# A change to a kernel

A Trainium2 kernel in raw Bass. Each change is traced through the code before it is run; then its result is given, and at the end why.

## The inputs

From the reference program:

~~~python
kernel_name = 'mk_gnn_preln_d4_gnn_r8_d1b04e'
~~~

The reference program's inputs, by name, type and shape:

~~~text
x: float32 [6250, 96]
src: int32 [206250]
dst: int32 [206250]
edge_attr_32: float32 [206250, 32]
edge_attr_96: float32 [206250, 96]
L0_gnn_W1: float32 [96, 192]
L0_gnn_b1: float32 [192]
L0_gnn_W2: float32 [192, 96]
L0_gnn_b2: float32 [96]
L0_gnn_eps: float32 [1]
L1_gnn_We: float32 [32, 96]
L1_gnn_be: float32 [96]
L1_gnn_W1: float32 [96, 96]
L1_gnn_b1: float32 [96]
L1_gnn_W2: float32 [96, 96]
L1_gnn_b2: float32 [96]
L1_gnn_gamma: float32 [96]
L1_gnn_beta: float32 [96]
L2_gnn_W_in: float32 [96, 96]
L2_gnn_b_in: float32 [96]
L2_gnn_gcn_W: float32 [3, 96, 96]
L2_gnn_gcn_b: float32 [3, 96]
L2_gnn_W_out: float32 [96, 96]
L2_gnn_b_out: float32 [96]
L3_gnn_W: float32 [3, 96, 96]
L3_gnn_att_src: float32 [3, 4, 24]
L3_gnn_att_dst: float32 [3, 4, 24]
L3_gnn_bias: float32 [3, 96]
~~~

## The kernel

This version passes the check below. Parts that the changes do not touch are left out, as marked.

~~~python
import concourse.bass as bass
from concourse import mybir
from contextlib import ExitStack
def gnn_kernel(nc, x, src, dst, edge_attr_32, edge_attr_96, L0_W1, L0_b1, L0_W2, L0_b2, L0_eps,
               L1_We, L1_be, L1_W1, L1_b1, L1_W2, L1_b2, L1_gamma, L1_beta,
               L2_W_in, L2_b_in, L2_gcn_W, L2_gcn_b, L2_W_out, L2_b_out,
               L3_W, L3_att_src, L3_att_dst, L3_bias, out):
    f32, i32, bf16, f16 = mybir.dt.float32, mybir.dt.int32, mybir.dt.bfloat16, mybir.dt.float16
    ALU, ACT, AX = mybir.AluOpType, mybir.ActivationFunctionType, mybir.AxisListType
    DVE, PE, SP, ACTE = (mybir.EngineType.DVE, mybir.EngineType.PE, mybir.EngineType.SP,
                         mybir.EngineType.Activation)
    ds = bass.ds
    P = 128
    N, D = x.shape
    E = src.shape[0]
    DE = edge_attr_32.shape[1]
    LAYERS, HEADS, C = L3_att_src.shape
    WT = D + HEADS
    NB = -(-N // P)
    Q = 4
    NG = -(-NB // Q)
    NBP = NG * Q
# ... lines 23 to 32 left out
    BATCHES = TILES // BT
# ... lines 34 to 42 left out
    KC = -(-STEPS // P)
    WIDE = Q * P
# ... lines 45 to 59 left out
    assert NG % 2 == 1 and NBP - NB == Q - 1 and PAIR_STEPS % RING == 0 and NB < SRCS - SORTED // WIDE and NB * P + EP <= NG * WIDE
# ... lines 61 to 63 left out
    with ctx:
        def sb(name, shape, dt=f32):
            return ctx.enter_context(nc.sbuf_tensor("sb_" + name, shape, dt))
        def sem(name):
            return ctx.enter_context(nc.semaphore(name))
        def dram(name, shape, dt):
            return nc.dram_tensor(name, shape, dt, kind="Internal").ap()
        table = dram("feature_table", [NBP * P, D], f32)
        gat_table = dram("attention_table", [NBP * P, WT], f32)
# ... lines 73 to 75 left out
        X = sb("X", [P, NBP, D])
        H = sb("H", [P, NBP, D])
        ACC = sb("ACC", [P, NBP, WT])
        CUT = sb("CUT", [P, BATCHES, P + 1], bf16)
# ... lines 80 to 86 left out
        HOT = sb("HOT", [P, 8, U, P])
        G = sb("G", [P, 8, U, WT])
# ... lines 89 to 93 left out
        scales = sb("scales", [P, HEADS])
        cut_now = sb("cut_now", [P, P + 1], bf16)
        lone = sb("lone", [P, 8])
        iota_row = sb("iota_row", [P, P])
# ... lines 98 to 104 stand in the diff
        DD = sb("DD", [P, NBP, HEADS])
        DDP = sb("DDP", [P, NBP, PARTS, HEADS], bf16)
        dinv = sb("dinv", [P, NBP])
        stat = sb("stat", [P, 2, NBP])
# ... lines 109 to 111 left out
        fronts_of = sb("fronts_of", [P, NBP])
        block_starts = DD[:, :, 0]
# ... lines 114 to 116 left out
        H_flat = H[:, :, :].rearrange("p b d -> p (b d)")
        ACC_flat = ACC[:, :, :].rearrange("p b d -> p (b d)")
        G_flat = G[:, :, :, :].rearrange("p s k d -> p (s k d)")
        HOT_flat = HOT[:, :, :, :].rearrange("p s k n -> p (s k n)")
# ... lines 121 to 124 left out
        zb, zT, hid = (a.rearrange("p (q a) -> p q a", q=2) for a in (
            HOT_flat[:, 7 * U * P:8 * U * P], EA_flat[:, 0:1024], G_flat[:, 8 * U * WT - 1024:8 * U * WT]))
# ... lines 127 to 130 left out
        row_parts = HOT_flat[:, 0:NB * PARTS * D // 2].bitcast(bf16).rearrange("p (s t d) -> p s t d", s=NB, t=PARTS)
        assert RING * ROWS_OF_STRIP * WIDE // 2 <= 8 * U * WT - 1024 and NB * PARTS * D // 2 <= 7 * U * P
# ... lines 133 to 139 left out
        keys = [G_flat[:, spare:spare + SORTED], HOT_flat[:, 3 * STEPS:3 * STEPS + SORTED]]
# ... lines 141 to 143 left out
        assert SORTED <= STEPS and spare + SORTED <= 3 * STEPS and 3 * STEPS + SORTED // 2 <= 8 * U * WT
        assert max(UN * U * WT, CHASE_RING * ROWS_OF_STRIP * WIDE // 2) <= spare
# ... lines 146 to 152 left out
        REL_neg = [HOT_flat[:, 3 * U * P:3 * U * P + TILES], H_flat[:, U * P:U * P + TILES]]
        begins, ends, chained = (H_flat[:, n * STEPS:(n + 1) * STEPS] for n in range(3))
        starts = HOT_flat[:, 0:STEPS]
        by_tile = HOT_flat[:, STEPS:STEPS + TILES].rearrange("p (b t) -> p b t", t=BT)
        by_tile16 = HOT_flat[:, 2 * STEPS:3 * STEPS].bitcast(bf16)[:, 0:TILES].rearrange("p (b t) -> p b t", t=BT)
        lane_of = HOT_flat[:, 4 * STEPS:4 * STEPS + P // BT * P].rearrange("p (q l) -> p q l", l=P)
        iota_k = H_flat[:, STEPS:2 * STEPS]
        dst_i = HOT_flat[0:EP, 0:EF].bitcast(i32)
        dst_block = HOT_flat[0:EP, EF:2 * EF].bitcast(bf16)[:, 0:EF]
        upper = HOT_flat[0:NB, 2 * EF:2 * EF + P][:, 0:NB]
        step_of = HOT_flat[0:NB, 2 * EF + P:2 * EF + 2 * P][:, 0:NB]
        edge_dv = HOT_flat[0:NB, 2 * EF + 2 * P:2 * EF + 3 * P]
        cnt = HOT_flat[:, 2 * EF + 3 * P:2 * EF + 3 * P + NB + 1]
        assert 2 * EF + 4 * P <= 3 * STEPS and NB < P
        less = ACC_flat[0:EP, 0:EF].bitcast(bf16)[:, 0:EF]
        ACCF = ACC[:, :, 0:D]
# ... lines 169 to 171 left out
        sums = [ctx.enter_context(nc.psum_tensor(f"sums{j}", [P, 2, 512], f32)) for j in range(2)]
        psA, psB, psC, psD = (ctx.enter_context(nc.psum_tensor(f"ps{c}", [P, 512], f32)) for c in "ABCD")
        def row(n):
            return ROWS[:, n:n + 1, :]
# ... lines 176 to 182 stand in the diff
        slots_ready, scattered, landed = sem("slots_ready"), [sem(f"scattered{n}") for n in range(2)], sem("landed")
        keys_sorted, keys_turned, due_ready = sem("keys_sorted"), sem("keys_turned"), sem("due_ready")
        parts_ready = sem("parts_ready")
        iota_done, consts_done = sem("iota_done"), sem("consts_done")
# ... lines 187 to 189 left out
        chain = sem("chain")
# ... lines 191 to 196 left out
        cuts_product, cuts_copied = sem("cuts_product"), sem("cuts_copied")
        CUTS = [(q, c) for q in range(P // BT) for c in range(0, KC, 4)]
        result_ready, out_done = sem("result_ready"), sem("out_done")
        NAMES = ["idx_ready", "attr_in0", "attr_in1", "hot_built", "rows_ready",
                 "seg_done", "acc_step", "ea_flipped", "ea_lifted", "ea_product", "summed",
                 "apart_made", "hot_read", "st_ready", "d_product", "d_copied",
# ... lines 203 to 209 stand in the diff
            "sums_made", "sums_taken", "front_made", "front_taken")} | {n: 1 for n in (
            "lifted", "taken", "hid_ready", "ea_lifted", "summed", "st_ready", "d_product",
            "d_copied", "hot_built")}
        LANE_STEPS, LANE_ASKS = 22, 5
# ... lines 214 to 226 left out
        dense = {n: NG for n in ("prepared", "staged", "flipped", "lifted", "made", "taken")}
        MOVES = {
# ... lines 229 to 231 left out
            "spread": spread,
            "chase": chase,
            "attend": segment | {"idx_ready": BATCHES, "rows_ready": GROUPS, "lane_step": LANE_STEPS * BATCHES,
                                 "lane_ask": LANE_ASKS * BATCHES, "lane_reply": LANE_ASKS * BATCHES,
# ... lines 236 to 242 stand in the diff
            "mlp1": dense | {"hid_product": NG, "hid_ready": NG},
            "mlp2": dense | {"hid_product": 2 * NG, "hid_ready": 2 * NG},
        }
        PLAN = [("L0", "sum_attr"), ("L0sum", "chase"), ("L0mlp", "mlp2"), ("L1", "sum_relu"),
                ("L1mlp", "mlp1"), ("in", "dense")]
        for l in range(LAYERS):
# ... lines 249 to 255 stand in the diff
        def in_pairs(engine, body):
            with engine.Fori(0, NG // 2) as pair:
                body(2 * pair, 0)
                body(2 * pair + 1, 1)
            body(NG - 1, 0)
        GATHERED = {name: [sem(f"gathered{slot}_{name}") for slot in range(UN if kind != "attend" else 8)]
                    for name, kind in PLAN if "idx_ready" in MOVES[kind]}
        class Stage:
            def __init__(self, name):
                n = [a for a, _ in PLAN].index(name)
                self.base = {s: START.get(s, 0) + sum(MOVES[k].get(s, 0) for _, k in PLAN[:n]) for s in NAMES}
                self.gathered = GATHERED.get(name)
                self.end = {s: self.base[s] + MOVES[PLAN[n][1]].get(s, 0) for s in NAMES}
        def freed(t, slots):
            return t.base["seg_done"] - slots
        def firsts(k, n, engine):
            return nc.values_load_multi_w_load_instructions(
                EB[32:33, ds(k, n)], engines=(engine,), min_val=0, max_val=E - P,
                skip_runtime_bounds_check_because="the plan clips them")[1]
        def blocks(k, n, engine):
            return nc.values_load_multi_w_load_instructions(
                EB[64:65, ds(k, n)], engines=(engine,), min_val=0, max_val=NB - 1,
# ... lines 278 to 284 left out
        def _(sp):
            for to, of in ((src_rows, src), (dst_rows, dst)):
                sp.dma_start(to[0:ET - 1, :], of[0:(ET - 1) * P].rearrange("(r e) -> r e", e=P)).then_inc(rows_in, 16)
            sp.dma_start(src_rows[ET - 1:ET, :], src[E - P:E].unsqueeze(0)).then_inc(rows_in, 16)
            sp.dma_start(dst_rows[ET - 1:ET, P - REM:P], dst[E - REM:E].unsqueeze(0)).then_inc(rows_in, 16)
            with nc.allow_non_contiguous_dma(reason="one number, repeated"):
                sp.dma_start(dst_rows[ET - 1, 0:P - REM].unsqueeze(1),
# ... lines 292 to 294 left out
            sp.dma_start(X[:, 0:FULL, :], x[0:FULL * P, :].rearrange("(b p) d -> p b d", p=P)).then_inc(x_in, 16)
            sp.wait_ge(consts_done, 2)
            sp.dma_start(X[0:REST, FULL, :], x[FULL * P:N, :]).then_inc(x_in, 16)
            vectors = [(R_L0B2, L0_b2), (R_BE, L1_be), (R_L1B2, L1_b2), (R_GAMMA, L1_gamma),
                       (R_BETA, L1_beta), (R_BIN, L2_b_in), (R_BOUT, L2_b_out)]
            for n, v in vectors:
                sp.dma_start(ROWS[:, n, :], v.partition_broadcast(P)).then_inc(const_in, 16)
            for n, m in [(R_GCNB, L2_gcn_b), (R_GATB, L3_bias),
                         (R_ASRC, L3_att_src.rearrange("l h c -> l (h c)")),
                         (R_ADST, L3_att_dst.rearrange("l h c -> l (h c)"))]:
                sp.dma_start(ROWS[:, n:n + LAYERS, :], m.partition_broadcast(P)).then_inc(const_in, 16)
# ... lines 306 to 309 left out
            sp.dma_start(WTS[:, W_L0A:W_L0B + 1, :], L0_W1.rearrange("k (q n) -> k q n", q=2)).then_inc(weights_in, 16)
            sp.dma_start(WTS[:, W_L0C:W_L0D + 1, :], L0_W2.rearrange("(q k) n -> k q n", q=2)).then_inc(weights_in, 16)
            sp.dma_start(WTS[:, W_L11, :], L1_W1).then_inc(weights_in, 16)
            sp.dma_start(WTS[:, W_L12, :], L1_W2).then_inc(weights_in, 16)
# ... lines 314 to 320 stand in the diff
            def store_table(to, of):
                tables[0] += 1
                sp.wait_ge(table_ready, tables[0])
                sp.dma_start(to.rearrange("(b p) d -> p b d", p=P), of).then_inc(table_stored, 16)
            def store_groups(t, to, of):
                by_block = to.rearrange("(b p) d -> p b d", p=P)
                with sp.Fori(0, NG) as g:
                    sp.wait_ge(SEM["taken"], g + (t.base["taken"] + 1))
                    sp.dma_start(by_block[:, ds(Q * g, Q), :], of[:, ds(Q * g, Q), :]).then_inc(table_stored, 16)
            def load_attrs(t, attr, width, freed):
                at, name = t.base[freed], SEM[freed]
                for half in range(2):
                    e = firsts(half * U, U, SP)
                    for n in range(U):
                        sp.dma_start(EA[:, half, n * width:(n + 1) * width],
                                     attr[ds(e[n], P), :]).then_inc(SEM[f"attr_in{half}"], 16)
                with sp.Fori(1, ITERS) as it:
                    e = firsts(2 * U * it, 2 * U, SP)
                    for half in range(2):
                        sp.wait_ge(name, 2 * it + (at + half - 1))
                        for n in range(U):
                            sp.dma_start(EA[:, half, n * width:(n + 1) * width],
                                         attr[ds(e[half * U + n], P), :]).then_inc(SEM[f"attr_in{half}"], 16)
            def load_tiles(t, attr):
                with sp.Fori(0, ROUNDS) as it:
                    for half in range(2):
                        e = firsts(UN * U * it + 2 * U * half, 2 * U, SP)
                        for j in range(2 * half, 2 * half + 2):
                            sp.wait_ge(SEM["seg_done"], UN * it + (freed(t, UN) + j + 1))
                            for n in range(U):
                                sp.dma_start(G[:, j, n, 0:D], attr[ds(e[j % 2 * U + n], P), :])\
                                  .then_inc(SEM[f"tile_in{j}"], 16)
            def chase_strips(t):
                def load(b, columns):
                    for k in range(STRIPS):
                        n = min(ROWS_OF_STRIP, NB - ROWS_OF_STRIP * k)
                        sp.wait_ge(SEM["strip_read"], STRIPS * b + (t.base["strip_read"] + k + 1 - CHASE_RING))
                        sp.dma_start(chase_ring[:, k % CHASE_RING, 0:n, 0:columns],
                                     counts[ds(b, 1), :, ROWS_OF_STRIP * k:ROWS_OF_STRIP * k + n, 0:columns].squeeze(0))\
                          .then_inc(SEM[f"strip_in{k % CHASE_RING}"], 16)
                sp.wait_ge(due_ready, 1)
                with sp.Fori(0, NG // 2) as pair:
                    for half in range(2):
                        sp.wait_ge(landed, nc.sync.value_load(due[0:1, ds(2 * pair + half, 1)], min_val=1, max_val=LANDINGS))
# ... lines 365 to 390 left out
            for l in range(LAYERS):
                sp.wait_ge(SEM["taken"], Stage(f"gcn{l}").base["taken"] + 1)
# ... lines 393 to 396 left out
            sp.dma_start(out[0:FULL * P, :].rearrange("(b p) d -> p b d", p=P), X[:, 0:FULL, :]).then_inc(out_done, 16)
            sp.dma_start(out[FULL * P:N, :], X[0:REST, FULL, :]).then_inc(out_done, 16)
            sp.wait_ge(out_done, 32)
        @block.gpsimd
        def _(pool):
# ... lines 402 to 419 left out
            def row_of(to, index, rows, landed):
                pool.indirect_dma_start(to, None, rows, bass.IndirectOffsetOnAxis(ap=index, axis=0)).then_inc(landed, 16)
# ... lines 422 to 442 left out
            def stage_blocks(t, z):
                def stage(g, half):
                    pool.wait_ge(SEM["prepared"], g + (t.base["prepared"] + 1))
                    pool.wait_ge(SEM["flipped"], g + (t.base["flipped"] - 1))
                    pool.tensor_copy(zb[:, half, 0:Q * D].rearrange("p (b d) -> p b d", b=Q),
                                     z[:, ds(Q * g, Q), 0:D]).then_inc(SEM["staged"], 1)
# ... lines 449 to 451 left out
            every_count = counts.rearrange("g p s n -> (g p s n)").unsqueeze(1)
# ... lines 453 to 465 left out
            stage_blocks(Stage("L0mlp"), ACC)
            stored(0)
            sums_of(Stage("L1"))
            stage_blocks(Stage("L1mlp"), ACC)
            stage_blocks(Stage("in"), H)
            for l in range(LAYERS):
                stage_blocks(Stage(f"gcn{l}"), H)
            stage_blocks(Stage("out"), H)
            for l in range(LAYERS):
                stage_blocks(Stage(f"gat{l}"), H)
                stored(1 + l)
                attention_rows(Stage(f"attend{l}"))
        @block.scalar
        def _(act):
            act.wait_ge(zeros_ready, 1)
            for g in range(NG):
                width = WIDE if g < NG - 1 else 2 * P
                act.dma_start(counts[g, :, 0:NB, 0:width],
                              zeros[:, 0:width].unsqueeze(1).broadcast_to([P, NB, width])).then_inc(zeroed, 16)
            roots = [0]
            def root(to, of):
# ... lines 487 to 497 stand in the diff
                    act.wait_ge(SEM["flipped"], g + (t.base["flipped"] + 1))
                    nc.scalar.activation(zT[0:D, half, :], psA[0:D, :], ACT.Copy).then_inc(SEM["lifted"], 1)
                    for q in range(halves):
                        act.wait_ge(SEM["hid_product"], halves * g + (t.base["hid_product"] + q + 1))
                        nc.scalar.activation(hid[0:D, q, :], (psB, psC)[q][0:D, :], ACT.Relu,
                                             bias=BCOL[:, bias + q:bias + q + 1]).then_inc(SEM["hid_ready"], 1)
                in_pairs(act, copy)
            for n, (q, c) in enumerate(CUTS):
                act.wait_ge(cuts_product, n + 1)
                to = CUT[:, 4 * c + q:min(4 * (c + 4), BATCHES):4, 0:P]
                nc.scalar.activation(to, (psA, psB, psC, psD)[n % 4][:, 0:to.shape[1] * P].rearrange("p (b e) -> p b e", e=P),
                                     ACT.Copy, scale=-BIG).then_inc(cuts_copied, 1)
            def hot_of(t, to, k, n, slots, place=0):
                act.wait_ge(SEM["seg_done"], n + (freed(t, slots) + 1))
                act.wait_ge(SEM["hot_built"], n + t.base["hot_built"])
                for c in range(U):
                    last = nc.scalar.activation(apart[place][:, c, :], iota_row[:, :], ACT.Abs,
                                                bias=REL_neg[place][:, ds(k + c, 1)])
                last.then_inc(SEM["apart_made"], 1)
                act.wait_ge(SEM["apart_made"], n + (t.base["apart_made"] + 1))
                nc.scalar.activation(HOT[:, to, :, :], apart[place], ACT.Relu, bias=1.0, scale=-1.0)\
# ... lines 519 to 529 left out
            def lift_attrs(half, at):
                act.wait_ge(SEM["ea_flipped"], at)
                half %= 2
                nc.scalar.activation(EA[:, half, U * DE:U * DE + 2 * P], psA[:, 0:2 * P], ACT.Copy)\
                  .then_inc(SEM["ea_lifted"], 1)
            def relu(half, at):
                act.wait_ge(SEM["summed"], at)
                nc.scalar.activation(G[:, half, :, 0:D], G[:, half, :, 0:D], ACT.Relu).then_inc(SEM["rows_ready"], 1)
# ... lines 538 to 550 left out
            root(HOT[:, 0, 1, 0:D], HOT[:, 0, 1, 0:D])
            for name in ["in"] + [f"gcn{l}" for l in range(LAYERS)] + ["out"]:
                if name == "in":
                    root(stat[:, 1, :], stat[:, 0, :])
# ... lines 555 to 561 stand in the diff
                    act.wait_ge(SEM["d_product"], 8 * it + (t.base["d_product"] + n))
                    nc.scalar.activation(ST[:, 0:4, :], psA[:, :].rearrange("p (a b) -> p a b", a=4), ACT.Copy)
                    nc.scalar.activation(ST[:, 4:8, :], psB[:, :].rearrange("p (a b) -> p a b", a=4), ACT.Copy)\
                      .then_inc(SEM["st_ready"], 1)
                    act.wait_ge(SEM["d_product"], 8 * it + (t.base["d_product"] + n + 1))
                    part = U * PARTS * HEADS
                    nc.scalar.activation(DL[:, slot // BG, slot % BG * part:(slot % BG + 1) * part],
                                         psC[:, 0:part], ACT.Copy).then_inc(SEM["d_copied"], 1)
                def exps(half, it):
                    act.wait_ge(SEM["exponent"], 4 * it + (t.base["exponent"] + 2 * half + 1))
                    nc.scalar.activation(WB[:, :, :], SB3, ACT.Exp)
                    nc.scalar.activation(G[:, BG * half:BG * (half + 1), :, D:WT].rearrange("p s k h -> p (s k) h"),
# ... lines 574 to 601 left out
        def _(pe):
# ... lines 603 to 610 left out
            for c in range(CHUNKS):
                part, to = slice(c * P, (c + 1) * P), slice(c % 4 * P, (c % 4 + 1) * P)
# ... lines 613 to 617 left out
            nc.tensor.matmul(psA[0:NB, 0:1], cnt[0:EP, 0:NB], ones[0:EP, 0:1], start=True, stop=True)
            give(nc.tensor.matmul(psA[0:NB, 1:2], cnt[0:EP, 1:NB + 1], ones[0:EP, 0:1], start=True, stop=True))
            pe.wait_ge(setup_operand, 2)
            give(nc.tensor.matmul(psA[0:NB, 2:3], upper[:, :], plan[0:NB, 3:4], start=True, stop=True))
            pe.wait_ge(setup_operand, 3)
            give(nc.tensor.matmul(psA[0:NB, 3:4], step_of[:, :], plan[0:NB, 5:6], start=True, stop=True))
            pe.wait_ge(setup_operand, 4)
            quarter = STEPS // 4
            for c in range(4):
                part = ind[0:NB, c * quarter:(c + 1) * quarter]
                nc.tensor.matmul(sums[c // 2][:, c % 2, 0:quarter], edge_dv[:, :], part, start=True, stop=True)
                last = nc.tensor.matmul((psA, psB, psC, psD)[c][:, 0:quarter], ones[0:NB, :], part, start=True, stop=True)
            give(last)
            pe.wait_ge(setup_operand, 5)
            pe.wait_ge(weights_in, (8 + P // DE) * 16)
            for n, w in enumerate(TURNED):
                last = nc.tensor.transpose(psA[0:D, n * D:(n + 1) * D], WTS[:, w, :], ident[0:D, 0:D])
            give(last)
            pe.wait_ge(setup_operand, 6)
            for c in range(KC):
                part = slice(c % 4 * P, (c % 4 + 1) * P)
                nc.tensor.transpose(sums[c // 8][:, c // 4 % 2, part], win_f[0][:, c * P:(c + 1) * P], ident[:, :])
                last = nc.tensor.transpose((psA, psB, psC, psD)[c // 4][:, part], win_f[1][:, c * P:(c + 1) * P], ident[:, :])
# ... lines 641 to 647 left out
            for n, (q, c) in enumerate(CUTS):
                if n >= 4:
                    pe.wait_ge(cuts_copied, n - 3)
                width = min(4, KC - c) * P
                nc.tensor.matmul((psA, psB, psC, psD)[n % 4][:, 0:width], lane_of[:, q, :],
                                 starts[:, c * P:c * P + width], start=True, stop=True).then_inc(cuts_product, 1)
            pe.wait_ge(cuts_copied, len(CUTS))
            def flip_blocks(t, g, half):
                pe.wait_ge(SEM["staged"], g + (t.base["staged"] + 1))
                pe.wait_ge(SEM["lifted"], g + t.base["lifted"])
# ... lines 658 to 670 stand in the diff
                    for half in range(2):
                        flip_blocks(t, 2 * pair + half + 1, 1 - half)
                        product(2 * pair + half, half)
                product(NG - 1, 0)
            def mlp_stage(t, halves, w1, w2):
                def hidden(g, half):
                    pe.wait_ge(SEM["lifted"], g + (t.base["lifted"] + 1))
                    pe.wait_ge(SEM["hid_ready"], halves * g + t.base["hid_ready"])
                    for h in range(halves):
                        nc.tensor.matmul((psB, psC)[h][0:D, :], WTS[:, w1 + h, :], zT[0:D, half, :],
                                         start=True, stop=True).then_inc(SEM["hid_product"], 1)
                def product(g):
                    pe.wait_ge(SEM["hid_ready"], halves * g + (t.base["hid_ready"] + halves))
                    pe.wait_ge(SEM["taken"], g + t.base["taken"])
                    for q in range(Q):
                        for h in range(halves):
                            last = nc.tensor.matmul(psD[:, q * D:(q + 1) * D], hid[0:D, h, q * P:(q + 1) * P],
                                                    WTS[:, w2 + h, :], start=(h == 0), stop=(h == halves - 1))
                    last.then_inc(SEM["made"], 1)
# ... lines 690 to 697 left out
            def segment_group(t, it, unroll, n, hot, slot, width):
                bank = sums[n % 2]
                pe.wait_ge(SEM["acc_step"], unroll * U * it + (t.base["acc_step"] + U * (n - 1)))
                for k in range(U):
                    last = nc.tensor.matmul(bank[:, k // 4, k % 4 * width:(k % 4 + 1) * width],
                                            HOT[:, hot, k, :], G[:, slot, k, 0:width], start=True, stop=True)
                last.then_inc(SEM["seg_done"], 1)
            def tile_sums(t, width):
# ... lines 706 to 784 left out
            def attr_product(half, attr_at, g1, g0):
# ... lines 786 to 788 left out
                for q in range(2):
                    last = nc.tensor.transpose(psA[:, q * P:(q + 1) * P], EA[:, half, q * P:(q + 1) * P], ident[:, :])
# ... lines 791 to 793 left out
                for q in range(2):
                    nc.tensor.matmul((psB, psC)[q][:, 0:4 * D], EA[:, half, U * DE + q * P:U * DE + (q + 1) * P],
# ... lines 796 to 810 left out
            attr_round(ROUNDS - 1, range(UN - 1))
            relu_sum(ROUNDS - 1, UN - 1)
            mlp_stage(Stage("L1mlp"), 1, W_L11, W_L12)
            for n in range(2):
# ... lines 815 to 829 stand in the diff
                    pe.wait_ge(SEM["st_ready"], 8 * it + (t2.base["st_ready"] + n))
                    for k in range(U):
                        last = nc.tensor.transpose((psA, psB)[k // 4][:, k % 4 * P:(k % 4 + 1) * P],
                                                   HOT[:, slot, k, :], ident[:, :])
                    last.then_inc(SEM["hot_read"], 1)
                def logits(it, n):
# ... lines 836 to 839 left out
                    for k in range(U):
                        last = nc.tensor.matmul(psC[:, k * part:(k + 1) * part], ST[:, k, :],
                                                DDP[:, ds(b[k], 1), :, :].rearrange("p b s h -> p (b s h)"),
                                                start=True, stop=True)
                    last.then_inc(SEM["d_product"], 1)
                def reply(it, half, n):
                    pe.wait_ge(SEM["lane_ask"], 2 * LANE_ASKS * it + (t2.base["lane_ask"] + LANE_ASKS * half + n + 1))
                    if n == 0:
                        last = nc.tensor.transpose(psD[:, 0:P], SB[:, :], ident[:, :])
                    elif n == 1:
                        last = nc.tensor.matmul(psD[:, P:2 * P + HEADS], ones[:, :], LW[:, 2, :], start=True, stop=True)
                    elif n == 2:
                        last = nc.tensor.matmul(psD[:, P:2 * P], ones[:, :], LW[:, 2, 0:P], start=True, stop=True)
                    elif n == 3:
                        last = nc.tensor.transpose(psD[:, 2 * P:3 * P], LW[:, 0, 0:P], ident[:, :])
                    else:
                        last = nc.tensor.matmul(psD[:, 3 * P:3 * P + HEADS], HOT[0:1, BG * half, 0, :],
# ... lines 857 to 901 left out
        def _(dve):
            done = [0]
            v = nc.vector
            def link(ins):
                done[0] += 1
                ins.then_inc(chain, 1)
                dve.wait_ge(chain, done[0])
# ... lines 909 to 914 left out
            v.memset(X[:, FULL:NBP, :], 0.0).then_inc(consts_done, 1)
# ... lines 916 to 1076 left out
            def over_blocks(vec):
                return vec.broadcast_to([P, NBP, D])
# ... lines 1079 to 1122 left out
            link(v.tensor_reduce(tile_of, ident[:, :].rearrange("p (t h) -> p t h", h=HEADS), AX.X, ALU.add))
            counts = [a[:, 0:TILES].rearrange("p (b t) -> p b t", t=BT) for a in (begins, ends)]
            for n in range(2):
                link(v.tensor_tensor(by_tile, counts[n], tile_of.unsqueeze(1).broadcast_to([P, BATCHES, BT]), ALU.mult))
                link(v.tensor_reduce(own[n][:, 0:BATCHES], by_tile, AX.X, ALU.add))
# ... lines 1128 to 1138 left out
            for n, (to, order) in enumerate(((FORE[:, :, 0:P], ALU.is_lt), (AFT[:, :, :], ALU.is_gt))):
# ... lines 1140 to 1142 left out
                link(v.tensor_tensor(by_tile, counts[1 - n], own[n][:, 0:BATCHES].unsqueeze(2).broadcast_to([P, BATCHES, BT]),
                                     ALU.is_equal))
                link(v.tensor_scalar(by_tile16, by_tile, -1.0, BIG, ALU.add, ALU.mult))
                link(v.tensor_tensor(to.rearrange("p b (t h) -> p b t h", h=HEADS),
                                     by_tile16.unsqueeze(3).broadcast_to([P, BATCHES, BT, HEADS]),
                                     side16.rearrange("p (t h) -> p t h", h=HEADS).unsqueeze(1)
                                     .broadcast_to([P, BATCHES, BT, HEADS]), ALU.min))
            prior = HOT_flat[:, STEPS:STEPS + BATCHES * HEADS].rearrange("p (b h) -> p b h", h=HEADS)
            link(v.memset(prior, 0.0))
            link(v.tensor_tensor(prior[:, 1:BATCHES, :],
                                 ends[:, BT - 1:TILES - 1:BT].unsqueeze(2).broadcast_to([P, BATCHES - 1, HEADS]),
                                 own[0][:, 1:BATCHES].unsqueeze(2).broadcast_to([P, BATCHES - 1, HEADS]), ALU.is_equal))
            link(v.tensor_tensor(prior, prior, same[:, 0:HEADS].unsqueeze(1).broadcast_to([P, BATCHES, HEADS]), ALU.mult))
            link(v.tensor_scalar(FORE[:, :, P:P + HEADS], prior, -1.0, BIG, ALU.add, ALU.mult))
            dve.wait_ge(x_in, 32)
            dve.wait_ge(const_in, 14 * 16)
# ... lines 1159 to 1164 stand in the diff
                b = blocks(unroll * U * it + U * n, U, DVE)
                dve.wait_ge(SEM["seg_done"], unroll * it + (t.base["seg_done"] + n + 1))
                for k in range(U):
                    to = ACC[:, ds(b[k], 1), 0:width].squeeze(1)
                    v.tensor_tensor(to, to, sums[n % 2][:, k // 4, k % 4 * width:(k % 4 + 1) * width], ALU.add)\
                     .then_inc(SEM["acc_step"], 1)
                    dve.wait_ge(SEM["acc_step"], unroll * U * it + (t.base["acc_step"] + U * n + k + 1))
            def sum_stage(t, width, prepare, gathers=True):
                def ready(it, j):
                    if prepare:
                        prepare(it, j)
                def sources(it, pair):
                    v.tensor_copy(NOW[:, pair, 0:2 * U], IDX[:, ds(UN * U * it + 2 * U * pair, 2 * U)])\
                     .then_inc(SEM["idx_ready"], 1)
                def turn(it, slots):
                    for j in slots:
# ... lines 1181 to 1184 left out
                        add_up(t, it, UN, j, width)
                        if gathers and j % 2 and len(slots) == UN:
                            sources(it + 1, j // 2)
                for pair in range(UN // 2 if gathers else 0):
                    sources(0, pair)
                ready(0, 0)
                with dve.Fori(0, ROUNDS - 1) as it:
# ... lines 1192 to 1201 stand in the diff
                if not prepare:
                    v.memset(plan[:, 7:8], 0.0).then_inc(SEM["prepared"], NG)
                    in_pairs(dve, use_group)
                else:
                    for g in range(AHEAD):
                        prepare_group(g)
                    with dve.Fori(0, (NG - AHEAD) // 2) as pair:
                        for half in range(2):
                            prepare_group(2 * pair + half + AHEAD)
                            use_group(2 * pair + half, half)
                    for g in range(NG - AHEAD, NG):
                        use_group(g, g % 2)
                dve.wait_ge(SEM["taken"], t.end["taken"])
            banks_of = [(sums[0][:, 0], sums[0][:, 1], sums[1][:, 0], sums[1][:, 1]), (psA, psB, psC, psD)]
            def whole(bank):
                return bank[:, 0:PARTS * D].rearrange("p (t d) -> p d t", t=PARTS)
            def chase_sums(t):
                def build(g, half):
                    dve.wait_ge(SEM["front_made"], g + (t.base["front_made"] - 1))
                    v.tensor_tensor(fronts[half], iota_row[:, :].unsqueeze(1).broadcast_to([P, Q, P]),
                                    fronts_of[:, ds(Q * g, Q)].unsqueeze(2).broadcast_to([P, Q, P]), ALU.is_equal)\
                     .then_inc(SEM["front_built"], 1)
                def use(n, half, blocks_of=Q):
                    dve.wait_ge(SEM["sums_made"], n + (t.base["sums_made"] + 1))
                    dve.wait_ge(SEM["sums_taken"], n + t.base["sums_taken"])
                    for q in range(blocks_of):
                        last = v.tensor_reduce(parted[:, q, :], whole(banks_of[half][q]), AX.X, ALU.add)
                    last.then_inc(SEM["sums_added"], 1)
                    dve.wait_ge(SEM["sums_added"], n + (t.base["sums_added"] + 1))
                    to = ACC[:, ds(Q * n, blocks_of), 0:D]
                    v.tensor_tensor(to, to, parted[:, 0:blocks_of, :], ALU.add).then_inc(SEM["sums_taken"], 1)
                def add_front(g, half, blocks_of=Q):
                    dve.wait_ge(SEM["front_made"], g + (t.base["front_made"] + 1))
                    to = ACC[:, ds(Q * g, blocks_of), 0:D]
                    v.tensor_tensor(to, to, (psC, psD)[half][:, 0:blocks_of * D].rearrange("p (b d) -> p b d", d=D), ALU.add)\
# ... lines 1237 to 1259 left out
            def take_sums(t):
# ... lines 1261 to 1265 left out
                def use(n, half, g, blocks_of=Q):
                    dve.wait_ge(SEM["sums_made"], n + (t.base["sums_made"] + 1))
                    dve.wait_ge(SEM["sums_taken"], n + t.base["sums_taken"])
                    for q in range(blocks_of):
                        last = v.tensor_reduce(parted[:, q, :], whole(banks_of[1 - half][q]), AX.X, ALU.add)
                    last.then_inc(SEM["sums_added"], 1)
                    dve.wait_ge(SEM["sums_added"], n + (t.base["sums_added"] + 1))
                    to = ACC[:, ds(Q * g, blocks_of), 0:D]
                    v.tensor_tensor(to, to, parted[:, 0:blocks_of, :], ALU.add).then_inc(SEM["sums_taken"], 1)
# ... lines 1275 to 1305 left out
            take(Stage("L0mlp"), lambda g, p: v.tensor_tensor(X[:, ds(Q * g, Q), :], p, X[:, ds(Q * g, Q), :], ALU.add),
                 banks=(psD, psD))
# ... lines 1308 to 1327 left out
            v.tensor_reduce(hot0, by_feature, AX.X, ALU.add).then_inc(feature_sums, 1)
# ... lines 1329 to 1333 left out
            v.tensor_reduce(hot1, ACC[:, 0:NB, 0:D].rearrange("p b d -> p d b"), AX.X, ALU.add).then_inc(feature_sums, 1)
# ... lines 1335 to 1344 left out
            take(Stage("in"), lambda g, p: v.tensor_tensor(
                H[:, ds(Q * g, Q), :], p, row(R_BIN).broadcast_to([P, Q, D]), ALU.add))
            def prepare_hop(l, t):
                def prepare(g):
                    part = ds(Q * g, Q)
                    into, agg = H[:, part, :], ACC[:, part, 0:D]
                    if l == 0:
                        return v.tensor_scalar(into, into, 0.0, None, ALU.max)
                    def hop_step(ins, n):
                        ins.then_inc(SEM["hop_step"], 1)
                        dve.wait_ge(SEM["hop_step"], 2 * g + (t.base["hop_step"] + n))
                    hop_step(v.tensor_tensor(agg, agg, dinv[:, part].unsqueeze(2).broadcast_to([P, Q, D]), ALU.mult), 1)
                    hop_step(v.tensor_tensor(agg, agg, row(R_GCNB + l - 1).broadcast_to([P, Q, D]), ALU.add), 2)
                    return v.scalar_tensor_tensor(into, agg, 0.0, into, ALU.max, ALU.add)
                return prepare
            for l in range(LAYERS):
                t = Stage(f"gcn{l}")
                def part_step(ins, g, n):
                    ins.then_inc(SEM["part_step"], 1)
                    dve.wait_ge(SEM["part_step"], PARTED * g + (t.base["part_step"] + n))
                def split(g, p):
                    blocks_of = NB - Q * g if isinstance(g, int) and g == NG - 1 else Q
                    part, rest = ds(Q * g, blocks_of), parted[:, 0:blocks_of, :]
                    row = ACC[:, part, 0:D]
                    part_step(v.tensor_tensor(ACC[:, ds(Q * g, Q), 0:D], p,
                                              dinv[:, ds(Q * g, Q)].unsqueeze(2).broadcast_to([P, Q, D]), ALU.mult), g, 1)
                    part_step(v.tensor_copy(row_parts[:, part, 0, :], row), g, 2)
                    part_step(v.tensor_tensor(rest, row, row_parts[:, part, 0, :], ALU.subtract), g, 3)
                    part_step(v.tensor_copy(row_parts[:, part, 1, :], rest), g, 4)
                    return v.tensor_tensor(row_parts[:, part, 2, :], rest, row_parts[:, part, 1, :], ALU.subtract)
                take(t, split, prepare=prepare_hop(l, t))
                take_sums(Stage(f"gcnsum{l}"))
            link(v.tensor_tensor(X[:, :, :], X[:, :, :], over_blocks(row(R_BOUT)), ALU.add))
            t = Stage("out")
            take(t, lambda g, p: v.tensor_tensor(X[:, ds(Q * g, Q), :], p, X[:, ds(Q * g, Q), :], ALU.add),
                 prepare=prepare_hop(LAYERS, t))
            normalise()
            for l in range(LAYERS):
# ... lines 1383 to 1399 stand in the diff
                        link(v.tensor_tensor(DD[:, :, :], DD[:, :, :], DDP[:, :, s, :], ALU.subtract))
                dve.wait_ge(table_stored, STORED[1 + l])
                v.tensor_scalar(REL_neg[1], REL[:, 0:TILES], -1.0, None, ALU.mult).then_inc(rel_ready, 1)
                def sources(it, half):
                    v.tensor_copy(NOW[:, half, :], IDX[:, ds(2 * BT * it + BT * half, BT)])\
# ... lines 1405 to 1407 left out
                link(v.memset(ACC[:, :, :], 0.0))
                link(v.memset(lone[:, :], -BIG))
                t = Stage(f"attend{l}")
                leaky = lambda to, of: v.scalar_tensor_tensor(to, of, SLOPE, of, ALU.mult, ALU.max)
# ... lines 1412 to 1428 left out
                def head(it, half, adds):
# ... lines 1430 to 1434 left out
                    ask_lane(v.tensor_tensor(SB3, G[:, BG * half:BG * (half + 1), :, D:WT].rearrange("p s k h -> p (s k) h"),
                                             OUT[:, ds(BT * batch_no, BT)].unsqueeze(2).broadcast_to([P, BT, HEADS]),
                                             ALU.add))
                    step(v.tensor_copy(cut_now[:, :], CUT[:, ds(batch_no, 1), :].squeeze(1)))
# ... lines 1439 to 1517 left out
                class Adds:
                    def __init__(self, it, half):
                        self.it, self.half, self.tile, self.blocks = it, half, 0, None
                    def __call__(self, n):
                        for k in range(self.tile, self.tile + n):
# ... lines 1523 to 1531 left out
                            to = ACC[:, ds(self.blocks[k % U], 1), :].squeeze(1)
                            v.tensor_tensor(to, to, sums[group % 2][:, k % U // 4, k % 4 * WT:(k % 4 + 1) * WT], ALU.add)\
# ... lines 1534 to 1551 left out
                    batch(it, 0)
                    batch(it, 1)
                batch(BATCHES // 2 - 1, 0, last=True)
                batch(BATCHES // 2 - 1, 1, more=False, last=True)
# ... lines 1556 to 1567 stand in the diff
        "L1_gnn_beta", "L2_gnn_W_in", "L2_gnn_b_in", "L2_gnn_gcn_W", "L2_gnn_gcn_b", "L2_gnn_W_out", "L2_gnn_b_out",
        "L3_gnn_W", "L3_gnn_att_src", "L3_gnn_att_dst", "L3_gnn_bias"]
def kernel(**inputs):
    import numpy as _np
# ... lines 1572 to 1585 left out
~~~

## The check

Each version is built for the chip and then run in the instruction-level simulator with its race detector on. The run must end, and the outputs must be finite and agree with the reference within bounds. A version can fail by a data race, a semaphore race, a deadlock, NaN or inf, wrong values, a read of memory that it has not written, or a refusal by the build. The simulator fills memory that was never written with NaN and refuses most reads of bytes that still belong to an earlier tile. The race detector takes semaphore waits and drains, with what follows from them, as order. Queue order serves between TensorE's matmuls and transposes, except in the row-tile case below; on another engine it does not order a compute instruction's write after an earlier compute instruction's read, whatever the distance. It also counts as data races, when nothing orders them, two engines on one PSUM bank and 32-partition quadrant, reads included; two matmuls from different row tiles of one tiling mode into one bank and quadrant; and two Pool instructions in which different Q7 cores both read or both write the same 16 partitions, the cores being counted from each operand's start partition. A wait on an engine's compute instruction covers its earlier compute instructions. Most reads of SBUF or PSUM bytes last written under another tensor's name are refused, padding included.

## Change 1, to the kernel above

~~~diff
--- before.py
+++ after.py
@@ -98,7 +98,8 @@
         iota_col = sb("iota_col", [P, 1])
         ident = sb("ident", [P, P])
         ones = sb("ones", [P, P])
-        WTS = sb("WTS", [D, 14, D])
+        WTS = sb("WTS", [D, 11, D])
+        WG = sb("WG", [D, LAYERS, WT + HEADS])
         WE = sb("WE", [P, P // DE, D])
         ROWS = sb("ROWS", [P, 7 + 4 * LAYERS, D])
         BCOL = sb("BCOL", [D, 3])
@@ -176,7 +177,6 @@
         R_L0B2, R_BE, R_L1B2, R_GAMMA, R_BETA, R_BIN, R_BOUT = range(7)
         R_GCNB, R_GATB, R_ASRC, R_ADST = 7, 7 + LAYERS, 7 + 2 * LAYERS, 7 + 3 * LAYERS
         W_L0A, W_L0B, W_L0C, W_L0D, W_L11, W_L12, W_IN, W_GCN, W_OUT = 0, 1, 2, 3, 4, 5, 6, 7, 10
-        W_GAT = 11
         TURNED = [W_IN, W_GCN, W_GCN + 1, W_GCN + 2, W_OUT]
         x_in, dst_in, const_in, weights_in = sem("x_in"), sem("dst_in"), sem("const_in"), sem("weights_in")
         src_in, places_in, zeros_ready, zeroed = sem("src_in"), sem("places_in"), sem("zeros_ready"), sem("zeroed")
@@ -203,7 +203,7 @@
                  "lane_step", "lane_ask", "lane_reply", "exponent", "exp_made",
                  "strip_read", "sums_made", "sums_added", "sums_taken", "front_built", "front_made", "front_taken", "virtual_ready",
                  "virtual_made",
-                 "prepared", "staged", "flipped", "lifted", "hid_product", "hid_ready", "made", "taken", "scored", "hop_step", "part_step"]
+                 "prepared", "staged", "flipped", "lifted", "hid_product", "hid_ready", "made", "taken", "hop_step", "part_step"]
         NAMES += [f"strip_in{n}" for n in range(RING)] + [f"tile_in{n}" for n in range(UN)]
         SEM = {n: sem(n) for n in NAMES}
         START = {"seg_done": 8, "acc_step": 2 * U, "flipped": 2, "made": 2, "strip_read": RING} | {n: 2 for n in (
@@ -236,7 +236,8 @@
                                  "exponent": 2 * BATCHES, "exp_made": 2 * BATCHES}
                       | {n: GROUPS for n in ("hot_read", "st_ready", "d_product", "d_copied")},
             "dense": dense,
-            "scores": dense | {"scored": NG},
+            "scores": dense,
+            "hop_scores": dense | {"hop_step": NG},
             "hop": dense | {"hop_step": 2 * NG},
             "split": dense | {"part_step": PARTED * NG},
             "hop_split": dense | {"hop_step": 2 * NG, "part_step": PARTED * NG},
@@ -249,7 +250,7 @@
             PLAN += [(f"gcn{l}", "hop_split" if l else "split"), (f"gcnsum{l}", "spread")]
         PLAN += [("out", "hop")]
         for l in range(LAYERS):
-            PLAN += [(f"gat{l}", "scores"), (f"attend{l}", "attend")]
+            PLAN += [(f"gat{l}", "hop_scores" if l else "scores"), (f"attend{l}", "attend")]
         STORED = [16] + [16 + 16 * NG * (n + 1) for n in range(LAYERS)]
         AHEAD = 3
         assert (NG - AHEAD) % 2 == 0
@@ -314,7 +315,7 @@
             sp.dma_start(WTS[:, W_IN, :], L2_W_in).then_inc(weights_in, 16)
             sp.dma_start(WTS[:, W_GCN:W_GCN + LAYERS, :], L2_gcn_W.rearrange("l a b -> a l b")).then_inc(weights_in, 16)
             sp.dma_start(WTS[:, W_OUT, :], L2_W_out).then_inc(weights_in, 16)
-            sp.dma_start(WTS[:, W_GAT:W_GAT + LAYERS, :], L3_W.rearrange("l a b -> a l b")).then_inc(weights_in, 16)
+            sp.dma_start(WG[:, :, 0:D], L3_W.rearrange("l a b -> a l b")).then_inc(weights_in, 16)
             for r in range(P // DE):
                 sp.dma_start(WE[r * DE:(r + 1) * DE, r, :], L1_We).then_inc(weights_in, 16)
             tables = [0]
@@ -487,11 +488,11 @@
                 roots[0] += 1
                 act.wait_ge(var_ready, roots[0])
                 nc.scalar.activation(to, of, ACT.Sqrt).then_inc(root_ready, 1)
-            def lift(t):
+            def lift(t, function=ACT.Copy):
                 def copy(g, half):
                     act.wait_ge(SEM["flipped"], g + (t.base["flipped"] + 1))
                     act.wait_ge(SEM["made"], g + (t.base["made"] - 1))
-                    nc.scalar.activation(zT[0:D, half, :], psA[0:D, :], ACT.Copy).then_inc(SEM["lifted"], 1)
+                    nc.scalar.activation(zT[0:D, half, :], psA[0:D, :], function).then_inc(SEM["lifted"], 1)
                 in_pairs(act, copy)
             def lift_mlp(t, halves, bias):
                 def copy(g, half):
@@ -555,7 +556,7 @@
                 lift(Stage(name))
             root(stat[:, 1, :], stat[:, 0, :])
             for l in range(LAYERS):
-                lift(Stage(f"gat{l}"))
+                lift(Stage(f"gat{l}"), ACT.Relu if l else ACT.Copy)
                 t = Stage(f"attend{l}")
                 def logits(slot, it, n):
                     act.wait_ge(SEM["hot_read"], 8 * it + (t.base["hot_read"] + n + 1))
@@ -658,13 +659,13 @@
                 for q in range(Q):
                     last = nc.tensor.transpose(psA[0:D, q * P:(q + 1) * P], zb[:, half, q * D:(q + 1) * D], ident[:, :])
                 last.then_inc(SEM["flipped"], 1)
-            def dense_stage(t, w):
+            def dense_stage(t, w, width=D):
                 def product(g, half):
                     pe.wait_ge(SEM["lifted"], g + (t.base["lifted"] + 1))
                     pe.wait_ge(SEM["taken"], g + (t.base["taken"] - 1))
                     for q in range(Q):
-                        last = nc.tensor.matmul((psD, psC)[half][:, q * D:(q + 1) * D],
-                                                zT[0:D, half, q * P:(q + 1) * P], WTS[:, w, :], start=True, stop=True)
+                        last = nc.tensor.matmul((psD, psC)[half][:, q * width:(q + 1) * width],
+                                                zT[0:D, half, q * P:(q + 1) * P], w, start=True, stop=True)
                     last.then_inc(SEM["made"], 1)
                 flip_blocks(t, 0, 0)
                 with pe.Fori(0, NG // 2) as pair:
@@ -815,15 +816,15 @@
                 pe.wait_ge(feature_sums, 1 + n)
                 nc.tensor.matmul(psB[:, n * D:(n + 1) * D], ones[:, :], HOT[:, 0, n, 0:D],
                                  start=True, stop=True).then_inc(feature_totals, 1)
-            dense_stage(Stage("in"), W_IN)
+            dense_stage(Stage("in"), WTS[:, W_IN, :])
             for l in range(LAYERS):
-                dense_stage(Stage(f"gcn{l}"), W_GCN + l)
+                dense_stage(Stage(f"gcn{l}"), WTS[:, W_GCN + l, :])
                 pe.wait_ge(SEM["taken"], Stage(f"gcn{l}").end["taken"])
                 spread_stage(Stage(f"gcnsum{l}"))
                 pe.wait_ge(SEM["sums_taken"], Stage(f"gcnsum{l}").end["sums_taken"])
-            dense_stage(Stage("out"), W_OUT)
+            dense_stage(Stage("out"), WTS[:, W_OUT, :])
             for l in range(LAYERS):
-                dense_stage(Stage(f"gat{l}"), W_GAT + l)
+                dense_stage(Stage(f"gat{l}"), WG[:, l, :], WT + HEADS)
                 t2 = Stage(f"attend{l}")
                 def flip_hot(slot, it, n):
                     pe.wait_ge(SEM["hot_built"], 8 * it + (t2.base["hot_built"] + n + 1))
@@ -1159,6 +1160,13 @@
             normalise()
             v.memset(G[:, 0:UN, :, D:D + 1], 1.0).then_inc(table_ready, 1)
             dve.wait_ge(cuts_copied, len(CUTS))
+            dve.wait_ge(weights_in, (8 + P // DE) * 16)
+            for l in range(LAYERS):
+                for n, r in enumerate((R_ASRC, R_ADST)):
+                    weighted = starts[0:D, (2 * l + n) * D:(2 * l + n + 1) * D]
+                    link(v.tensor_tensor(weighted, WG[:, l, 0:D], ROWS[0:D, r + l, :], ALU.mult))
+                    link(v.tensor_reduce(WG[:, l, D + n * HEADS:D + (n + 1) * HEADS],
+                                         weighted.rearrange("p (h c) -> p h c", h=HEADS), AX.X, ALU.add))
             v.tensor_scalar(REL_neg[0], REL[:, 0:TILES], -1.0, None, ALU.mult).then_inc(rel_ready, 1)
             link(v.memset(ACC[:, :, :], 0.0))
             def add_up(t, it, unroll, n, width):
@@ -1192,10 +1200,10 @@
                     turn(it, range(UN))
                 turn(ROUNDS - 1, range(UN - 1))
                 add_up(t, ROUNDS - 1, UN, UN - 1, width)
-            def take(t, use, banks=(psD, psC), prepare=None):
+            def take(t, use, banks=(psD, psC), prepare=None, width=D):
                 def use_group(g, half):
                     dve.wait_ge(SEM["made"], g + (t.base["made"] + 1))
-                    use(g, banks[half][:, 0:Q * D].rearrange("p (b d) -> p b d", b=Q)).then_inc(SEM["taken"], 1)
+                    use(g, banks[half][:, 0:Q * width].rearrange("p (b d) -> p b d", b=Q)).then_inc(SEM["taken"], 1)
                 def prepare_group(g):
                     ins = prepare(g)
                     ins.then_inc(SEM["prepared"], 1)
@@ -1383,17 +1391,17 @@
                 score = Stage(f"gat{l}")
                 def attend_to(g, p):
                     part = ds(Q * g, Q)
-                    by_head = [H[:, part, :], HOT_flat[:, 0:Q * D].rearrange("p (b d) -> p b d", b=Q)]
-                    dve.wait_ge(SEM["taken"], g + score.base["taken"])
-                    v.tensor_copy(ACC[:, part, 0:D], p)
-                    for n, r in enumerate((R_ASRC, R_ADST)):
-                        last = v.tensor_tensor(by_head[n], p, row(r + l).broadcast_to([P, Q, D]), ALU.mult)
-                    last.then_inc(SEM["scored"], 1)
-                    dve.wait_ge(SEM["scored"], g + (score.base["scored"] + 1))
-                    for n, to in enumerate((ACC[:, part, D:WT], DD[:, part, :])):
-                        last = v.tensor_reduce(to, by_head[n].rearrange("p b (h c) -> p b h c", h=HEADS), AX.X, ALU.add)
-                    return last
-                take(score, attend_to)
+                    v.tensor_copy(ACC[:, part, :], p[:, :, 0:WT])
+                    return v.tensor_copy(DD[:, part, :], p[:, :, WT:WT + HEADS])
+                def prepare_layer(g):
+                    part = ds(Q * g, Q)
+                    v.tensor_tensor(H[:, part, :].rearrange("p b (h c) -> p b h c", h=HEADS),
+                                    ACC[:, part, 0:D].rearrange("p b (h c) -> p b h c", h=HEADS),
+                                    ACC[:, part, D:WT].unsqueeze(3).broadcast_to([P, Q, HEADS, C]), ALU.mult)\
+                     .then_inc(SEM["hop_step"], 1)
+                    dve.wait_ge(SEM["hop_step"], g + (score.base["hop_step"] + 1))
+                    return v.tensor_tensor(H[:, part, :], H[:, part, :], row(R_GATB + l - 1).broadcast_to([P, Q, D]), ALU.add)
+                take(score, attend_to, prepare=prepare_layer if l else None, width=WT + HEADS)
                 for s in range(PARTS):
                     link(v.tensor_copy(DDP[:, :, s, :], DD[:, :, :]))
                     if s < PARTS - 1:
@@ -1556,12 +1564,10 @@
                 dve.wait_ge(SEM["acc_step"], t.end["acc_step"])
                 link(v.tensor_scalar(ACC[:, :, D:WT], ACC[:, :, D:WT], 1e-16, None, ALU.add))
                 link(v.reciprocal(ACC[:, :, D:WT], ACC[:, :, D:WT]))
-                for h in range(HEADS):
-                    part = ACC[:, :, h * C:(h + 1) * C]
-                    link(v.tensor_tensor(part, part, ACC[:, :, D + h:D + h + 1].broadcast_to([P, NBP, C]), ALU.mult))
-                link(v.tensor_tensor(ACCF, ACCF, over_blocks(row(R_GATB + l)), ALU.add))
-                if l < LAYERS - 1:
-                    link(v.tensor_scalar(H[:, :, :], ACCF, 0.0, None, ALU.max))
+            for h in range(HEADS):
+                part = ACC[:, :, h * C:(h + 1) * C]
+                link(v.tensor_tensor(part, part, ACC[:, :, D + h:D + h + 1].broadcast_to([P, NBP, C]), ALU.mult))
+            link(v.tensor_tensor(ACCF, ACCF, over_blocks(row(R_GATB + LAYERS - 1)), ALU.add))
             v.scalar_tensor_tensor(X[:, :, :], ACCF, 0.0, X[:, :, :], ALU.max, ALU.add).then_inc(result_ready, 1)
 _INS = ["x", "src", "dst", "edge_attr_32", "edge_attr_96", "L0_gnn_W1", "L0_gnn_b1", "L0_gnn_W2", "L0_gnn_b2",
         "L0_gnn_eps", "L1_gnn_We", "L1_gnn_be", "L1_gnn_W1", "L1_gnn_b1", "L1_gnn_W2", "L1_gnn_b2", "L1_gnn_gamma",
~~~

### Trace

1. The diff, hunk by hunk.
 - SBUF: WTS goes from 14 to 11 rows; new WG [D, LAYERS, WT+HEADS].
 - Names: `W_GAT` and semaphore `scored` go. `scores` becomes plain `dense`; new kind `hop_scores` adds `hop_step` NG. PLAN uses it for gat1 onward.
 - SP: L3_W is loaded into `WG[:, :, 0:D]`.
 - ACT: `lift` takes a function, Relu for gat layers l>0.
 - PE: `dense_stage` takes the operand and a width; psD/psC columns are `q * width`.
 - DVE setup: wait on weights_in, products in `starts` (HOT_flat), reductions into WG's last columns.
 - DVE `take`: width. `attend_to` becomes two copies; new `prepare_layer`.
 - DVE tail: head scaling and bias move out of the loop for the last layer; the relu into H goes.

2. Sizes. `load_tiles` puts an attr row in `G[..., 0:D]`, so D is the 96 of edge_attr_96. `lane_of` and the ident view `(t h)` tie HEADS to P/BT; HEADS is 4 if BT is 32. Those values give WT = 100, WT+HEADS = 104 and C = 24. Four products take 416 fp32 columns of a 512-column bank. WTS loses 3*96*4 = 1152 bytes per partition and WG takes 3*104*4 = 1248, so growth is 96 bytes; the total cannot be formed from the printed lines.

3. Is `(8 + P // DE) * 16` still the full weights_in count? Printed DMAs: L0A, L0C, L11, L12, IN, GCN, OUT and WG make 8, plus P//DE for WE. PE waits for the same number. SP reaches these DMAs after `sp.wait_ge(consts_done, 2)`, which belongs to early setup and does not depend on the new wait; PE also needs this same total before its weight transposes, and DVE has already passed `cuts_copied`, which comes after those. The new wait cannot deadlock.

4. Is WG the right matrix? GAT rows are not in TURNED, so rhs is W[in, out]. `weighted = W[k, h*C+c] * att[h, c]` and the sum over c gives one column per head. x @ that column equals (xW)·att, differing in fp32 rounding only. ASRC (n=0) lands at D..D+3, ADST (n=1) at D+4..D+7. `ROWS[0:D, r + l, :]` is loaded with partition_broadcast, and `const_in` 14*16 was waited for just before. Both inputs start at partition 0. Every WG byte is written: 0:D by DMA, the rest by the reduces.

5. `starts` as scratch: (2l+n)*96 runs to 576 with three layers. `starts` was last read by PE's cuts matmuls. Each is followed by `cuts_product`, an ACT copy and `cuts_copied`, and DVE waits for `len(CUTS)`. Are there 576 columns? KC reaches into psD (`c // 4` indexing four banks), so STEPS is well over 1000. Six disjoint slices are used, each op linked, so read after write is covered.

6. Can anyone write HOT[:, 0] while `weighted` is in use? `table_ready` is given before the new code, so SP may start `load_tiles`. None of the printed gather and load targets is HOT. ACT's `hot_of` writes HOT, but reads REL_neg[0], whose producer gives `rel_ready` after the linked reductions. The wait for rel_ready is in left-out lines; it would have to exist for REL_neg itself. Pool's zb sits at 7*U*P, and key scratch at 3*STEPS. No overlap.

7. PE reads WG in gat0, long after. The reductions are waited for by DVE through `chain`, and gat0's product waits on `lifted`, which follows `prepared`, a later DVE increment. Ordered.

8. Semaphore arithmetic for gat1. `hop_step` base comes from PLAN; each group gives 1 and waits `g + base + 1`: group 0 waits base+1, group NG-1 waits base+NG, matching `hop_scores`. gat0 has no prepare and no hop_step, matching `scores`. In `take`, groups 0..2 are prepared, then the loop prepares 3, 4, ... and uses 0, 1, ..., and the tail uses NG-3..NG-1; `prepared` totals NG. NG-3 is even, so `g % 2` agrees with PE's halves, `product(NG - 1, 0)` included.

9. Deadlock? use(0) needs made(0), and PE flips group 1 first, needing prepared 1. Three are given ahead. For middle g, PE flips g+1 while g+3 is prepared. Pool needs flipped of g-2 only and ACT needs made up to g-1. The cycle does not close.

10. DVE write after read on ACC: `prepare_layer` reads ACC group g, and `attend_to` later writes the same group. Does anything but queue order separate them? The reading multiply increments hop_step and DVE waits for it at once, which closes this. The second op reads and writes H after that same wait, and `prepared` is on the second op, so Pool sees final H.

11. H: REL_neg[1] lives in H_flat and ACT reads it during attend. The first new write to H comes after `dve.wait_ge(SEM["acc_step"], t.end[...])`. ACT's Abs is followed by apart_made, Relu, PE's segment matmuls, seg_done and DVE's adds. The linked tensor_scalar and reciprocal also remain, so DVE's own earlier reads are covered. REL_neg[1] is rewritten after `take`, whose last wait on taken follows Pool's reads of H through staged, flipped, lifted and made.

12. `attend_to` lost its `taken` wait. What did it protect? The HOT scratch of by_head, reused each group; that is gone. The two copies write different tensors, ACC and DD. `taken` sits on the DD copy and a wait on it covers the earlier ACC copy, so SP's store of ACC and PE's reuse of the bank are ordered. psD group g is rewritten at g+2, after `taken >= base + g + 1`. Old SP reads of ACC ended at `table_stored, STORED[1 + l]`.

13. PSUM collisions: half 0 is psD and half 1 psC; PE writes the other bank while DVE reads. psA is read by ACT, and the next flip waits for `lifted`. At the attend-to-gat boundary DVE's psD reads precede `prepared`, and ACT's psC copies were consumed through d_copied.

14. Operand forms: the multiply uses [P, 4, HEADS, C], partition plus three free dims. ACC steps are WT, C, 1; the broadcast scale is WT, 1, 0. The setup masks use the same rank. PSUM appears as a single input in each copy, outputs are SBUF. The Trainium skill's page on VectorE puts no PSUM bar on such copies.

15. Values for l>0: H = ACC * reciprocal + bias of layer l-1, stored without relu; transposition commutes with relu, and ACT applies it on the lift. Padding blocks give 0 * 1e16 + bias, finite. No printed consumer needs the relued H. The last layer gets its scaling, `R_GATB + LAYERS - 1`, and the final max, from ACC whose D:WT holds reciprocals. gat0 keeps Copy.

16. No fault stands. The riskiest access is `attend_to` overwriting ACC that `prepare_layer` read, closed by `dve.wait_ge(SEM["hop_step"], g + (score.base["hop_step"] + 1))`; next is the scratch in `starts`, closed by `dve.wait_ge(cuts_copied, len(CUTS))`. What remains is risk in left-out lines. The forecast is a pass.

Verdict before the run: it passes the check (chance of passing: 89 in 100).

### Result

The version passed the check. It also gave the right result on a Trainium2 chip.

## Why change 1 passed

A near version failed with a data race:

~~~text
RaceCondition: Single-core race (core 0)
WRITE(sb_HOT) without proper synchronization with prior op READ(sb_HOT) which is PE instruction #91, but this WRITE is only synchronized with PE instructions through #78.
Prior Instruction I-12165 :  PE Matmult wait:S[cuts_copied]>=9 out=[dt.float32@psA_set:[[512, 128], [1, 512]]] in=[dt.float32@sb_HOT_set:[[8192, 128], [1, 512]], dt.float32@sb_HOT_set+7040:[[8192, 128], [1, 128]]] start_tensor_calc=True stop_tensor_calc=True tile_size=(128, 128) tile_position=(0, 0)  update:S[cuts_product]++1
[cut]
~~~

From that version to this one:

~~~diff
--- before.py
+++ after.py
@@ -1158,4 +1158,8 @@
             dve.wait_ge(x_in, 32)
             dve.wait_ge(const_in, 14 * 16)
+            normalise()
+            v.memset(G[:, 0:UN, :, D:D + 1], 1.0).then_inc(table_ready, 1)
+            dve.wait_ge(cuts_copied, len(CUTS))
+            dve.wait_ge(weights_in, (8 + P // DE) * 16)
             for l in range(LAYERS):
                 for n, r in enumerate((R_ASRC, R_ADST)):
@@ -1164,7 +1168,4 @@
                     link(v.tensor_reduce(WG[:, l, D + n * HEADS:D + (n + 1) * HEADS],
                                          weighted.rearrange("p (h c) -> p h c", h=HEADS), AX.X, ALU.add))
-            normalise()
-            v.memset(G[:, 0:UN, :, D:D + 1], 1.0).then_inc(table_ready, 1)
-            dve.wait_ge(cuts_copied, len(CUTS))
             v.tensor_scalar(REL_neg[0], REL[:, 0:TILES], -1.0, None, ALU.mult).then_inc(rel_ready, 1)
             link(v.memset(ACC[:, :, :], 0.0))
~~~

The place most easily broken is the new scratch: `weighted = starts[0:D, ...]` lies at the start of HOT, which PE still reads as `starts[:, c * P:c * P + width]` in the cuts matmuls. Here `dve.wait_ge(cuts_copied, len(CUTS))` stands before the loop. Each copy on ACT follows its `cuts_product`, so that count covers every matmul.

The near version had the loop above that wait. Its message reports a HOT write ordered only through PE #78, against the read by PE #91. The matmul printed waits for `cuts_copied>=9`, so n = 12. With four column starts per q, that is q = 3, c = 0, the last matmul to read HOT columns 0 to 511. The message does not print the write; likely it is the first product into `weighted`. The rule, from the check, is that semaphore waits order engines; position in the text does not. That version differs in the `weights_in` wait too, but the message does not concern WG.

In the attention stages, `hop_step` is waited for between the read of ACC in `prepare_layer` and its overwrite in `attend_to`. `taken` sits on the second copy and covers both. A version without these waits is not run. The weight columns reorder the score sums, equal in algebra and different only in fp32 rounding, and `ACT.Relu` on the lift replaces the relu into H.

The trace in hindsight. Step 5 decided it: it names the cuts matmuls as the old readers and the wait for `len(CUTS)` as what orders them. Step 16 puts this access second, behind the ACC overwrite, though it is the one the near run shows failing. Two details are false. Step 5: "(2l+n)*96 runs to 576"; that start reaches 480, and the slice's end, (2l+n+1)*96, reaches 576. Step 9: "ACT needs made up to g-1"; the wait `g + (t.base["made"] - 1)` asks for g-1 products, so groups up to g-2. Neither changes the outcome. Step 2 inferred D and HEADS, and step 6 rested on a left-out wait for `rel_ready`. The pass settles that the build accepts the space and operands, and that no race was found there.

To carry over. When a change borrows a setup buffer as scratch for new work on another engine, find the last matmul that reads those columns and check that the wait covering it stands before the first scratch write.
